# A change to a kernel

A Trainium2 kernel in raw Bass. Each change is traced through the code before it is run; then its result is given, and at the end why.

## The inputs

From the reference program:

~~~python
kernel_name = 'mk_flamingo_gated_d4_seqx_r8_118cc3'
~~~

The reference program's inputs, by name, type and shape:

~~~text
x: float32 [32, 64, 128]
ctx_768: float32 [32, 64, 96]
g_xattn: float32 [4]
g_ffn: float32 [4]
L0_xattn_W_d2v: float32 [128, 96]
L0_xattn_b_d2v: float32 [128]
L0_xattn_W_img: float32 [128, 128]
L0_xattn_b_img: float32 [128]
L0_xattn_W_txt: float32 [128, 128]
L0_xattn_b_txt: float32 [128]
L0_xattn_W_att0: float32 [64, 128]
L0_xattn_b_att0: float32 [64]
L0_xattn_W_att1: float32 [64, 128]
L0_xattn_b_att1: float32 [64]
L0_xattn_W_f1: float32 [512, 256]
L0_xattn_b_f1: float32 [512]
L0_xattn_W_f2: float32 [128, 512]
L0_xattn_b_f2: float32 [128]
L0_ffn_w_gate: float32 [384, 128]
L0_ffn_w_up: float32 [384, 128]
L0_ffn_w_down: float32 [128, 384]
L1_xattn_W_Q: float32 [128, 128]
L1_xattn_W_K: float32 [96, 128]
L1_xattn_W_V: float32 [96, 128]
L1_xattn_W_O: float32 [128, 128]
L1_xattn_ln_lat_g: float32 [128]
L1_xattn_ln_lat_b: float32 [128]
L1_xattn_ln_in_g: float32 [96]
L1_xattn_ln_in_b: float32 [96]
L1_ffn_switch_w: float32 [128, 8]
L1_ffn_switch_b: float32 [8]
L1_ffn_w1: float32 [8, 128, 512]
L1_ffn_b1: float32 [8, 512]
L1_ffn_w2: float32 [8, 512, 128]
L1_ffn_b2: float32 [8, 128]
L2_xattn_Wq: float32 [128, 128]
L2_xattn_bq: float32 [128]
L2_xattn_Wk: float32 [96, 128]
L2_xattn_bk: float32 [128]
L2_xattn_Wv: float32 [96, 128]
L2_xattn_bv: float32 [128]
L2_xattn_Wo: float32 [128, 128]
L2_xattn_bo: float32 [128]
L2_ffn_ln1_g: float32 [128]
L2_ffn_ln1_b: float32 [128]
L2_ffn_attn_w: float32 [128, 128]
L2_ffn_ln2_g: float32 [128]
L2_ffn_ln2_b: float32 [128]
L2_ffn_gate_w: float32 [8, 128]
L2_ffn_gate_proj: float32 [8, 512, 128]
L2_ffn_up_proj: float32 [8, 512, 128]
L2_ffn_down_proj: float32 [8, 128, 512]
L3_xattn_Wq: float32 [128, 1024]
L3_xattn_Wk: float32 [96, 1024]
L3_xattn_Wv: float32 [96, 1024]
L3_xattn_Wo: float32 [1024, 128]
L3_xattn_bo: float32 [128]
L3_ffn_gate_w: float32 [128, 8]
L3_ffn_gate_b: float32 [8]
L3_ffn_w1: float32 [8, 128, 512]
L3_ffn_b1: float32 [8, 512]
L3_ffn_w2: float32 [8, 512, 128]
L3_ffn_b2: float32 [8, 128]
~~~

## The kernel

This version passes the check below. Parts that the changes do not touch are left out, as marked.

~~~python
from contextlib import ExitStack
import numpy as np
import concourse.bass as bass
from concourse import mybir
F32 = mybir.dt.float32
# ... lines 6 to 11 stand in the diff
RED = bass.bass_isa.ReduceOp
P = 128
B, S, D, C = 32, 64, 128, 96
T = B * S
NT = T // P
# ... lines 17 to 19 left out
NC = T // CH
E = 8
F = 512
NF = F // P
# ... lines 24 to 28 left out
ARENA = TABLE + 3 * E * F
MAGIC = 1.5 * 2.0 ** 23
TOPK = {1: 1, 2: 2, 3: 2}
NQ = {l: -(-(TOPK[l] * NT + E - 1) // 4) * 4 for l in TOPK}
QB = {l: sum(NQ[m] for m in TOPK if m < l) for l in TOPK}
HMM = {1: 1, 2: 2, 3: 1}
HB = {l: sum(NQ[m] * HMM[m] for m in TOPK if m < l) for l in TOPK}
KB = {l: sum(TOPK[m] for m in TOPK if m < l) for l in TOPK}
# ... lines 37 to 42 stand in the diff
    def __init__(self, eng, sem, default):
        self.eng, self.sem, self.default = eng, sem, default
        self.base, self.n, self.pending = {}, {}, []
    def __call__(self, ins, name=None, by=1):
        name = name or self.default
        ins.then_inc(self.sem(name), by)
        self.add(name, by)
        return ins
    def add(self, name, by):
# ... lines 52 to 54 left out
    def wait(self):
        for name in self.pending:
            self.eng.wait_ge(self.sem(name), self.base.get(name, 0) + self.n[name])
        self.pending = []
    def enter(self, i, steps):
        self.outer, self.steps = dict(self.n), steps
        for name, k in steps.items():
            self.base[name] = self.n.get(name, 0) + i * k
            self.n[name] = 0
    def leave(self, turns):
        for name, k in self.steps.items():
            assert self.n[name] == k, (name, self.n[name], k)
            self.n[name] = self.outer.get(name, 0) + turns * k
        self.base, self.pending = {}, list(self.steps)
def flamingo_kernel(nc, a, out, last=2 * LAYERS):
    ctx = ExitStack()
    with ctx:
        def sb(name, shape, dt=F32):
            return ctx.enter_context(nc.sbuf_tensor(name, shape, dt))
        sems = {}
        def sem(name):
            if name not in sems:
                sems[name] = ctx.enter_context(nc.semaphore(name))
            return sems[name]
        ps = ctx.enter_context(nc.psum_tensor("ps", [P, 8, CH], F32))
        ident = sb("ident", [P, P])
        identb = sb("identb", [P, P], BF16)
        ones = sb("ones", [1, P])
        headmask = {1: sb("headmask1", [P, 2]), 2: sb("headmask2", [P, 4])}
        gates = sb("gates", [P, 8])
        invcount = sb("invcount", [P, 7])
        before = sb("before", [P, P], BF16)
# ... lines 87 to 92 stand in the diff
        x = sb("x", [P, NT, D])
        xh = sb("xh", [P, NT, D])
        xnT = sb("xnT", [P, T])
        ctxT = sb("ctxT", [C, T])
        ctxnT = sb("ctxnT", [C, T])
# ... lines 98 to 104 left out
        def view(lo, n, p=P):
            return arena[0:p, lo:lo + n]
# ... lines 107 to 148 left out
        oh1 = sb("oh1", [P, NT, E])
        oh2 = sb("oh2", [P, NT, E])
        ohb = sb("ohb", [P, NT * E], BF16)
        tmpe = sb("tmpe", [P, NT, E])
# ... lines 153 to 160 stand in the diff
        idle = sb("idle", [P, 32])
# ... lines 162 to 169 stand in the diff
        def table(l):
            return view(TABLE, E * WE[l]).rearrange("p (e n) -> p e n", e=E)
        hT = view(0, 1024).rearrange("p (u f t) -> p u f t", u=2, f=NF)
# ... lines 173 to 180 stand in the diff
        def _(sp):
            def load(dst, src, s):
                loads[s.name] = loads.get(s.name, 0) + 1
                sp.dma_start(dst, src, allow_slow_non_contiguous=True).then_inc(s, 16)
            cr = a["ctx_768"].rearrange("b s d -> (b s) d").rearrange("(j p) d -> p j d", p=P)
            load(view(0, NT * C).rearrange("p (j d) -> p j d", d=C), cr, sem("loaded_ctx"))
            for i, nm in enumerate(("w_gate", "w_up")):
                load(wff[:, 3 * i:3 * i + 3, :], a["L0_ffn_" + nm].rearrange("(c p) n -> p c n", p=P), sem("loaded_wff"))
            load(wff[:, 6:9, :], a["L0_ffn_w_down"].rearrange("p (c n) -> p c n", c=3), sem("loaded_wff"))
# ... lines 190 to 192 left out
            for i, nm in enumerate(("b_d2v", "b_img", "b_txt")):
                load(bias0[:, i:i + 1], col(a["L0_xattn_" + nm]), w)
            for i, nm in enumerate(("L0_xattn_b_att0", "L0_xattn_b_att1")):
                for h in range(2):
                    load(bias0[64 * h:64 * h + 64, 3 + i:4 + i], col(a[nm]), w)
                    load(batt[:, i, 64 * h:64 * h + 64], a[nm].rearrange("(o n) -> o n", o=1).partition_broadcast(P), w)
            load(bias0[:, 5:9], a["L0_xattn_b_f1"].rearrange("(f p) -> p f", p=P), w)
            load(bf2[:, :], a["L0_xattn_b_f2"].rearrange("(o n) -> o n", o=1).partition_broadcast(P), w)
            load(gates[:, 0:4], a["g_xattn"].rearrange("(o n) -> o n", o=1).partition_broadcast(P), w)
            load(gates[:, 4:8], a["g_ffn"].rearrange("(o n) -> o n", o=1).partition_broadcast(P), w)
            r = sem("loaded_rest")
            load(wq[1][:, :], a["L1_xattn_W_Q"], r)
            load(wk[1][:, :], a["L1_xattn_W_K"], r)
            load(wv[1][:, :], a["L1_xattn_W_V"], r)
            load(wo[1][:, 0, :], a["L1_xattn_W_O"], r)
            for i, nm in enumerate(("L1_xattn_ln_lat_g", "L1_xattn_ln_lat_b")):
                load(lng[:, i:i + 1], col(a[nm]), r)
            for i, nm in enumerate(("L1_xattn_ln_in_g", "L1_xattn_ln_in_b")):
                load(lng[0:C, 2 + i:3 + i], col(a[nm]), r)
            for i, nm in enumerate(("ln1_g", "ln1_b", "ln2_g", "ln2_b")):
                load(lng[:, 4 + i:5 + i], col(a["L2_ffn_" + nm]), r)
            for l in (2, 3):
                load(wq[l][:, :], a[f"L{l}_xattn_Wq"], r)
                load(wk[l][:, :], a[f"L{l}_xattn_Wk"], r)
                load(wv[l][:, :], a[f"L{l}_xattn_Wv"], r)
                load(wo[l][:, :, :], a[f"L{l}_xattn_Wo"].rearrange("(c p) n -> p c n", p=P), r)
            load(bqk[:, 0:1], col(a["L2_xattn_bq"]), r)
            load(bqk[:, 1:2], col(a["L2_xattn_bk"]), r)
            row = lambda v: v.rearrange("(o n) -> o n", o=1)
            load(bv2[:, :], col(a["L2_xattn_bv"]), r)
            load(rows[:, 0, :], row(a["L2_xattn_bo"]), r)
            load(rows[:, 1, :], row(a["L3_xattn_bo"]), r)
            load(gw[1][:, :], a["L1_ffn_switch_w"], r)
            load(gw[3][:, :], a["L3_ffn_gate_w"], r)
            load(gwn[:, :], a["L2_ffn_gate_w"], r)
            load(gb[:, 0, :], row(a["L1_ffn_switch_b"]).partition_broadcast(P), r)
# ... lines 229 to 236 stand in the diff
                t, par = table(l), sem("loaded_experts")
# ... lines 238 to 244 stand in the diff
                            load(t[:, e, F * i:F * i + F].rearrange("p (f n) -> p f n", n=P),
                                 a["L2_ffn_" + nm][e].rearrange("(f k) n -> k f n", k=P), par)
                    load(t[:, :, 2 * F:3 * F], a["L2_ffn_down_proj"].rearrange("e k n -> k e n"), par)
# ... lines 248 to 286 stand in the diff
        N_PAR.update({l: N_PAR.get(l, 0) for l in TOPK})
        N_W0, N_B0, N_REST = 9, loads[sem("loaded_b0").name], loads[sem("loaded_rest").name]
        ctok = view(0, NT * C).rearrange("p (j d) -> p j d", d=C)
        qctx = view(1536, 768).bitcast(BF16).rearrange("p (j d) -> p j d", d=C)
        rnd = view(2304, 2048)
        qT = view(4352, 1024).bitcast(BF16)
        qtok = view(5376, 1024).bitcast(BF16).rearrange("p (j d) -> p j d", d=D)
# ... lines 294 to 296 left out
        ktok = [view(14592 + 2048 * i, 2048).rearrange("p (j d) -> p j d", d=D) for i in range(2)]
# ... lines 298 to 304 left out
        h0 = view(10496, 8192).rearrange("p (f t) -> p f t", f=NF)
        qh = view(0, 4096).bitcast(BF16).rearrange("p (f t) -> p f t", f=NF)
        up0 = view(0, NI * T).rearrange("p (f t) -> p f t", f=NI)
        gate0 = view(6144, NI * T).rearrange("p (f t) -> p f t", f=NI)
        sig0 = view(12288, NI * T).rearrange("p (f t) -> p f t", f=NI)
# ... lines 310 to 352 left out
        def _(g):
            own = Own(g, sem, "gp_own")
            own(g.memset(ident[:, :], 0.0))
            own(g.memset(ones[:, :], 1.0))
            own(g.memset(onesb[:, :], 1.0))
            own(g.memset(zero[:, :], 0.0))
            own(g.memset(magic[:, :], MAGIC))
# ... lines 360 to 365 stand in the diff
            for e in range(E):
                own(g.memset(rank[:, e:e + 1], float(E - e)))
            own.wait()
            own(g.affine_select(out=ident[:, :], in_=ident[:, :], compare_op=ALU.not_equal, fill=1.0, base=0,
                                pattern=[[-1, P]], channel_multiplier=1))
            own(g.affine_select(out=before[:, :], in_=onesb[:, :], compare_op=ALU.is_gt, fill=0.0, base=0,
# ... lines 372 to 377 stand in the diff
            sum_rows()
            n_max = 6 + (5 if last >= 2 else 0)
            for k in range(n_max):
                g.wait_ge(sem("amaxp_ready"), k + 1)
                g.partition_all_reduce(amaxg[:, :], amaxp[:, :], P, RED.max).then_inc(sem("amaxg_ready"), 1)
            for l in (1, 2, 3):
                if last < 2 * l + 1:
                    continue
                src = ctxnT if l == 1 else ctxT
                g.wait_ge(sem("norm_feature"), NC * (3 if l == 1 else 1) + 0)
                g.wait_ge(sem("att_open"), l)
                if l != 3:
                    g.memset(att(l)["v_all"], 0.0).then_inc(sem("v_cleared"), 1)
                with g.Fori(0, NG) as i:
                    g.wait_ge(sem(f"v_mm_{l}"), 4 * i + 4 if l == 3 else i + 1)
# ... lines 393 to 410 stand in the diff
            k_norm = [0]
            k_max = [0]
            def statistics(src, tiles):
                for j in tiles:
                    own(v.bn_stats(bst[:, j, :], src[:, j, :]))
            def normalise(src, width, kind, outs, done=0):
                statistics(src, range(done, NT))
# ... lines 418 to 422 left out
                v.tensor_scalar(st1[:, :], mv[:, :, 1], EPS, None, ALU.add).then_inc(sem("var_ready"), 1)
# ... lines 424 to 427 left out
                if kind != "one":
# ... lines 429 to 432 left out
                    v.tensor_scalar(st1[:, :], rstd2[:, :], EPS, None, ALU.add).then_inc(sem("var_ready"), 1)
# ... lines 434 to 439 left out
                for j in range(NT):
                    if kind == "both":
                        own(v.tensor_scalar(outs[1][:, j, :], src[:, j, :], mv[:, j, 0:1], rstd[:, j:j + 1],
                                            ALU.subtract, ALU.mult))
                    v.tensor_scalar(outs[0][:, j, :], src[:, j, :], mv[:, j, 0:1], last_r[:, j:j + 1],
                                    ALU.subtract, ALU.mult).then_inc(sem("norm_ready"), 1)
                k_norm[0] += 1
            def scale_from(parts, floor, levels):
                own.wait()
                v.tensor_reduce(amaxp[:, :], parts, AX.X, ALU.max, apply_absolute_value=True).then_inc(sem("amaxp_ready"), 1)
# ... lines 450 to 458 left out
            def quantise(dst, src, scratch):
# ... lines 460 to 473 left out
            v.sem_inc(sem("wsum_ready"), 1)
# ... lines 475 to 488 left out
            v.sem_inc(sem("q0_ready"), 1)
# ... lines 490 to 504 left out
            v.sem_inc(sem("wff_ready"), 1)
# ... lines 506 to 511 left out
            v.sem_inc(sem("qctx_ready"), 1)
# ... lines 513 to 517 left out
            v.wait_ge(sem("norm_ready"), 2 * NT)
# ... lines 519 to 523 left out
            v.sem_inc(sem("qtok_ready"), 1)
            def chunk_maxima(buf, name, base=0, n=NC):
                for c in range(n):
                    v.wait_ge(sem(name), base + c + 1)
# ... lines 528 to 534 left out
            v.sem_inc(sem("qT_ready"), 1)
# ... lines 536 to 544 left out
            v.sem_inc(sem("qT_ready"), 1)
# ... lines 546 to 554 left out
            for r in range(2):
                for u in range(2):
                    lo = 8 * u
# ... lines 558 to 562 left out
                    v.tensor_tensor(pr, sp_, smax[:, lo:lo + 8].unsqueeze(2).to_broadcast([P, 8, S]),
                                    ALU.subtract).then_inc(sem("s0_sub"), 1)
                for u in range(2):
                    lo = 8 * u
# ... lines 567 to 589 left out
            v.sem_inc(sem("qT_ready"), 1)
# ... lines 591 to 602 left out
            for f in range(NF):
# ... lines 604 to 606 left out
                v.tensor_scalar(qh[:, f, :], h0[:, f, :], MAGIC, None, ALU.subtract).then_inc(sem("qh_ready"), 1)
# ... lines 608 to 618 left out
            def finish():
                own.wait()
                v.sem_inc(sem("x_final"), 1)
# ... lines 622 to 624 left out
            v.wait_ge(sem("norm_ready"), 3 * NT)
# ... lines 626 to 637 left out
            v.sem_inc(sem("xq_ready"), 1)
            flat = lambda b: b[:, :, :].rearrange("p f t -> p (f t)")
            for w, buf in ((0, gate0), (1, up0)):
# ... lines 641 to 646 left out
                if w:
                    v.sem_inc(sem("scale_ready"), 1)
# ... lines 649 to 660 left out
            v.sem_inc(sem("scale_ready"), 1)
# ... lines 662 to 668 left out
            v.sem_inc(sem("scale_ready"), 1)
# ... lines 670 to 674 left out
            def attention(l):
# ... lines 676 to 763 left out
                v.sem_inc(sem(f"x_added_{l}"), 1)
                own.add(f"x_added_{l}", 1)
                v.sem_inc(sem(f"s_sub_{l}"), 2)
                own.add(f"s_sub_{l}", 2)
                if l == 2:
                    v.tensor_copy(bvs[:, :], bv2[:, 0:1].to_broadcast([P, P])).then_inc(sem("bvs_ready"), 1)
# ... lines 770 to 801 left out
            def experts(l):
                bc = lambda q: q[:, :].unsqueeze(2).to_broadcast([P, NT, E])
# ... lines 804 to 810 left out
                else:
                    own(v.tensor_tensor(lg[:, :, :], logits, gb[:, l // 2, :].unsqueeze(1).to_broadcast([P, NT, E]), ALU.add))
                own.wait()
                one_hot(oh1, lg, v1)
                if l == 1:
                    v.tensor_copy(ohb[:, :], flat(oh1)).then_inc(sem("choice_ready"), 1)
                    v.tensor_tensor(tmpe[:, :, :], lg[:, :, :], bc(v1), ALU.subtract).then_inc(sem("route_sub"), 1)
                    v.wait_ge(sem("route_exp"), 1)
                    own(v.tensor_reduce(v2[:, :], tmpe[:, :, :], AX.X, ALU.add))
# ... lines 820 to 824 left out
                else:
                    own(v.scalar_tensor_tensor(tmpe[:, :, :], oh1[:, :, :], -3.0e38, lg[:, :, :], ALU.mult, ALU.add))
                    own.wait()
                    one_hot(oh2, tmpe, v2)
                    v.tensor_tensor(ohb[:, :], flat(oh1), flat(oh2), ALU.add).then_inc(sem("choice_ready"), 1)
                    v.tensor_tensor(v3[:, :], v2[:, :], v1[:, :], ALU.subtract).then_inc(sem("route_sub"), 1)
                    v.wait_ge(sem("route_exp"), l)
                    own(v.tensor_scalar(v1[:, :], v3[:, :], 1.0, None, ALU.add))
# ... lines 833 to 840 left out
                own(v.tensor_scalar(tiles_a[:, E:], ps[:, 5, 0:E], 1.0 / P, 63.5 / P, ALU.mult, ALU.add))
                own.wait()
                own(v.tensor_scalar(tiles_a[:, E:], tiles_a[:, E:], MAGIC, None, ALU.add))
                own.wait()
                own(v.tensor_scalar(tiles_a[:, E:], tiles_a[:, E:], MAGIC, None, ALU.subtract))
                for k, (dst, src) in enumerate(((tiles_b, tiles_a), (tiles_a, tiles_b), (tiles_b, tiles_a))):
                    own.wait()
                    own(v.tensor_tensor(dst[:, E:], src[:, E:], src[:, E - 2 ** k:2 * E - 2 ** k], ALU.add))
                own.wait()
                first = tiles_b[:, E - 1:2 * E - 1]
                own(v.tensor_scalar(firstrow[:, :], first, float(P), None, ALU.mult))
# ... lines 852 to 866 stand in the diff
                own(v.tensor_reduce(expert_f[:, 0:nq], reached[:, 0:nq, :], AX.X, ALU.add))
                own.wait()
                own(v.tensor_scalar(expert_of[:, 0:nq], expert_f[:, 0:nq], 1.0, None, ALU.subtract))
                own.wait()
                def stage(i, s_):
                    e = v.value_load(expert_of[0:1, 4 * i + s_:4 * i + s_ + 1] if isinstance(i, int) else
                                     expert_of[0:1, bass.ds(4 * i + s_, 1)], min_val=0, max_val=E - 1)
# ... lines 874 to 890 stand in the diff
                        if not (final and s_ >= 2):
                            stage(i, s_ + 2)
                        if l == 2:
                            v.wait_ge(sem("h_mm"), 8 * i + (HB[l] + 2 * s_ + 2))
                            v.wait_ge(sem("silu_ready"), 4 * i + (s_ + 1))
                            v.tensor_tensor(hT[:, s_ % 2, :, :].rearrange("p f t -> p (f t)"), sg[:, s_ % 2, :], ps[:, 2 + s_ % 2, :], ALU.mult
# ... lines 897 to 899 left out
                v.wait_ge(sem("loaded_experts"), 16 * N_PAR[l])
                if l == 1:
                    v.sem_inc(sem("y_taken"), 2)
                if l == 2:
# ... lines 904 to 916 stand in the diff
                            own(v.scalar_tensor_tensor(x[:, j, :], ytok[:, k, j, :], w[:, j:j + 1], x[:, j, :],
                                                       ALU.mult, ALU.add))
                    if n < 3:
                        own.wait()
                        statistics(x, range(4 * n, 4 * n + 4))
                own.wait()
            for l in (1, 2, 3):
                normalise(x, D, "two" if l == 1 else "one", [xh], NT - 4)
                v.sem_inc(sem("att_open"), 1)
# ... lines 926 to 928 left out
                if l != 2:
                    normalise(x, D, "one", [xh], NT - 2)
                else:
                    normalise(x, D, "both", [xh, hres], NT - 2)
                    own.wait()
                    for c in range(NC):
                        v.wait_ge(sem("attw_mm"), c + 1)
                        own(v.tensor_tensor(hres[:, 4 * c:4 * c + 4, :], hres[:, 4 * c:4 * c + 4, :],
                                            ps[:, 4 + c % 2, :].rearrange("p (j d) -> p j d", d=D), ALU.add), "hres_ready")
                    own.wait()
                    own(v.scalar_tensor_tensor(x[:, :, :], hres[:, :, :], gates[:, 6:7], x[:, :, :], ALU.mult, ALU.add))
                    normalise(hres, D, "one", [xh])
# ... lines 941 to 944 left out
        def _(s):
# ... lines 946 to 949 left out
            def fetch_table(fn):
                s.activation(idle[:, k_idle[0]:k_idle[0] + 1], ident[:, 0:1], fn)
                k_idle[0] += 1
            def deviations(kind="one"):
                fetch_table(ACT.Sqrt)
                for _ in range(SQRTS[kind]):
# ... lines 956 to 958 left out
            def to_feature(dst, w=P, g=None, b=None):
                m = m_tr[0]
                for c in range(NC):
                    s.wait_ge(sem("norm_T"), NC * m + c + 1)
                    o, i_ = dst[0:w, CH * c:CH * c + CH], ps[0:w, c % 2, :]
# ... lines 964 to 969 left out
            def fetch_weight(dst, src):
                s.dma_start(dst, src, allow_slow_non_contiguous=True).then_inc(sem("loaded_w0"), 16)
# ... lines 972 to 986 left out
            for n in range(3):
                s.wait_ge(sem("q0_T"), n + 1)
                k = min(8, 17 - 8 * n)
                src = ps[:, n, :].bitcast(BF16).rearrange("p (k n) -> p k n", n=P)
                if n == 0:
                    own(s.copy(q0T[0:C, 0, :], src[0:C, 0, :]))
                    s.copy(q0T[:, 1:8, :], src[:, 1:8, :]).then_inc(sem("q0T_ready"), 1)
                else:
                    s.copy(q0T[:, 8 * n:8 * n + k, :], src[:, 0:k, :]).then_inc(sem("q0T_ready"), 1)
# ... lines 996 to 1006 left out
            def linear(base, name, dst, sc, bi, banks=4):
                for c in range(NC):
                    s.wait_ge(sem("lin0"), base + c + 1)
# ... lines 1010 to 1023 left out
            s.sem_inc(sem("act0_ready"), NC)
# ... lines 1025 to 1067 left out
            def attention(l):
# ... lines 1069 to 1096 left out
                def values(i):
                    if l == 3:
                        for j in range(4):
                            s.wait_ge(sem(f"v_mm_{l}"), 4 * i + (j + 5))
                            s.copy(t["v"][:, j // 2, 512 * (j % 2):512 * (j % 2) + 512], ps[:, 7 - j % 2, :]
                                   ).then_inc(sem(f"v_ready_{l}"), 1)
                        return
                    s.wait_ge(sem(f"v_mm_{l}"), i + 2)
                    dh = P // HEADS[l]
                    for c in range(2):
                        r = slice(64 * c, 64 * c + 64)
                        ins = s.copy(t["v_own"][r, :, :, 32 * c:32 * c + dh],
                                     ps[r, 7, 0:GT].rearrange("p (b j d) -> p b j d", b=8, d=dh))
                    ins.then_inc(sem(f"v_ready_{l}"), 1)
# ... lines 1111 to 1149 left out
                if l != 3:
                    s.wait_ge(sem("v_cleared"), l)
                    s.sem_inc(sem(f"o_other_{l}"), 2)
# ... lines 1153 to 1155 left out
                with s.Fori(0, NG - 1) as i:
                    group(i, True)
                group(NG - 1, False)
            def experts(l):
# ... lines 1160 to 1165 left out
                if l == 2:
                    t = table(l)
                    for n in range(3 * E):
                        s.wait_ge(sem("wexp_T"), n + 1)
                        s.copy(t[:, n // 3, F * (n % 3):F * (n % 3) + F], ps[:, n % 4, :]).then_inc(sem("wexpT_ready"), 1)
                fn = ACT.Gelu_apprx_tanh if l == 1 else ACT.Relu
                def operand(i, s_):
                    s.wait_ge(sem("xq_T"), 4 * i + (QB[l] + s_ + 1))
                    o, src = xqT[:, s_ % 2, :], ps[:, 6 + s_ % 2, 0:P]
                    if l == 2:
                        ins = s.activation(o, src, ACT.Identity, bias=lng[:, 7:8], scale=lng[:, 6:7])
                    else:
                        ins = s.copy(o, src)
                    ins.then_inc(sem("xqT_ready"), 1)
                def hidden(i, s_):
                    if l == 2:
# ... lines 1182 to 1188 stand in the diff
                                     ).then_inc(sem("hidden_ready"), 1)
                fetch_table(fn if l != 2 else ACT.Silu)
                operand(0, 0)
                turns = NQ[l] // 4
# ... lines 1193 to 1197 left out
                with s.Fori(0, turns - 1) as i:
                    turn(i)
                turn(turns - 1, final=True)
# ... lines 1201 to 1225 left out
        def _(t_):
# ... lines 1227 to 1229 left out
            def tiles_T(src, w, wait, feature):
                m = m_tr[0]
                for c in range(NC):
                    if c >= 2:
                        pe.wait_ge(sem("norm_feature"), feature + c - 1)
                    for k in range(4):
                        j = 4 * c + k
                        if wait:
                            pe.wait_ge(sem("norm_ready"), NT * k_norm[0] + j + 1)
# ... lines 1239 to 1245 left out
            for n in range(17):
                src = q0[:, 0:96] if n == 0 else q0[:, 96 + 128 * (n - 1):96 + 128 * n]
# ... lines 1248 to 1273 left out
            for c in range(NC):
                if c >= 2:
                    pe.wait_ge(sem("norm_feature"), NC + 2 * (c - 1))
                for k in range(4):
                    j = 4 * c + k
                    pe.wait_ge(sem("norm_ready"), j + 1)
# ... lines 1280 to 1363 left out
            pe.wait_ge(sem("qh_ready"), NF)
            pe.wait_ge(sem("h0_ready"), NF * NC)
# ... lines 1366 to 1393 left out
            def attention(l):
# ... lines 1395 to 1398 left out
                def apart():
                    pe.sem_inc(sem("waited"), 1)
# ... lines 1401 to 1446 left out
                def scores(i, u):
# ... lines 1448 to 1452 left out
                    if l != 3:
                        r = 32 * u
                        for c in range(2):
                            for hh in range(2):
                                lo = S * (2 * hh + c)
# ... lines 1458 to 1460 left out
                    else:
                        r = 64 * (u % 2)
                        for c in range(2):
                            for k in range(4):
                                ch = 4 * (u // 2) + k
                                for hh in range(2):
                                    lo = S * (2 * hh + c)
# ... lines 1468 to 1478 left out
                def values(i, u):
                    pe.wait_ge(sem("pT_ready"), UNITS * i + (UB[l] + u + 1))
                    if l != 3:
                        pe.wait_ge(sem(f"o_other_{l}"), UNITS * i + (u + 1))
                        for hh in range(2):
                            for k in range(sub):
                                ins = pe.matmul(ps[0:64, 4 + u % 2, S * hh:S * hh + S],
                                                t["v"][:, 4 * hh + u, 64 * k:64 * k + 64],
                                                t["pt"][:, u % 2, k, S * hh:S * hh + S], start=(k == 0), stop=(k == sub - 1))
                        ins.then_inc(sem(f"av_mm_{l}"), 1)
                        return
                    apart()
                    for hh in range(2):
                        for k in range(sub):
                            for c in range(2):
                                r = 64 * c
                                pt = t["pt"][r:r + 64, u % 2, k, 64 * hh:64 * hh + 64]
                                h = 2 * (4 * (u // 2) + k) + u % 2
                                q = 64 * (u % 2)
                                o = ps[q:q + 64, 4 + c, P * k + S * hh:P * k + S * hh + S]
                                ins = pe.matmul(o, t["v"][r:r + 64, hh, d * h:d * h + d], pt, start=True, stop=True)
                    if u % 2:
                        ins.then_inc(sem(f"av_mm_{l}"), 1)
# ... lines 1502 to 1515 left out
                def group(i, first=False, more=True):
# ... lines 1517 to 1522 left out
                    values(i, 0)
# ... lines 1524 to 1527 left out
                    values(i, 1)
# ... lines 1529 to 1534 left out
                    values(i, 2)
# ... lines 1536 to 1538 left out
                    values(i, 3)
# ... lines 1540 to 1552 left out
                with pe.Fori(1, NG - 1) as i:
                    group(i)
                group(NG - 1, more=False)
                project_out(NG - 1)
            def experts(l):
                for j in range(NT):
# ... lines 1559 to 1564 stand in the diff
                for j in range(1, NT):
                    pe.matmul(ps[:, 6, E * j:w], onesb[:, :], ohb[:, 0:w - E * j], start=False, stop=(j == NT - 1))
                for j in range(NT):
# ... lines 1568 to 1583 stand in the diff
                def hidden(i, s_):
                    pe.wait_ge(sem("xqT_ready"), 4 * i + (QB[l] + s_ + 1))
                    pe.wait_ge(sem("w_staged"), 4 * i + (QB[l] + s_ + 1))
                    for m in range(2 if l == 2 else 1):
                        for f in range(NF):
                            lo = F * m + P * f
                            ins = pe.matmul(ps[:, 2 * m + s_ % 2, P * f:P * f + P], wst[:, s_ % 4, lo:lo + P],
# ... lines 1591 to 1604 stand in the diff
                    for s_ in range(4):
                        if not (final and s_ == 3):
                            load_T(i, s_ + 1)
                        hidden(i, s_)
# ... lines 1609 to 1612 left out
                turns = NQ[l] // 4
                with pe.Fori(1, turns - 1) as i:
                    turn(i)
                turn(turns - 1, final=True)
                output(turns - 1, 3)
            for l in (1, 2, 3):
# ... lines 1619 to 1623 left out
                if l == 2:
                    pe.transpose(ps[:, 7, 0:P], attw[:, :], ident[:, :])
                    pe.transpose(ps[:, 7, P:P + E], gwn[:, :], ident[0:E, 0:E]).then_inc(sem("prep2_T"), 1)
# ... lines 1627 to 1639 left out
_OUTS = [((B, S, D), "float32")]
def kernel(**inputs):
# ... lines 1642 to 1647 left out
    for name, value in inputs.items():
        arr = _np.ascontiguousarray(value)
        arrays[f"in_{name}"] = arr
        args[name] = nc.dram_tensor(f"in_{name}", arr.shape, _mybir.dt.from_np(arr.dtype), kind="ExternalInput").ap()
    shape, dtype = _OUTS[0]
    out = nc.dram_tensor("out_0", shape, _mybir.dt.from_np(_np.dtype(dtype)), kind="ExternalOutput").ap()
# ... lines 1654 to 1656 left out
~~~

## The check

Each version is built for the chip and then run in the instruction-level simulator with its race detector on. The run must end, and the outputs must be finite and agree with the reference within bounds. A version can fail by a data race, a semaphore race, a deadlock, NaN or inf, wrong values, a read of memory that it has not written, or a refusal by the build. The simulator fills memory that was never written with NaN and refuses most reads of bytes that still belong to an earlier tile.

## Change 1, to the kernel above

~~~diff
--- before.py
+++ after.py
@@ -6,6 +6,7 @@
 BF16 = mybir.dt.bfloat16
 I32 = mybir.dt.int32
 U32 = mybir.dt.uint32
+F16 = mybir.dt.float16
 ALU = mybir.AluOpType
 ACT = mybir.ActivationFunctionType
 AX = mybir.AxisListType
@@ -37,6 +38,10 @@
 GB = {l: NG * (l - 1) for l in TOPK}
 UB = {l: 4 * GB[l] for l in TOPK}
 WE = {1: 2 * F + D + NF, 2: 3 * F, 3: 2 * F + D + NF}
+WS = {1: F + D + NF, 2: 2 * F, 3: F + D + NF}
+NORMS = {1: 5, 2: 8, 3: 10}
+NQM = max(NQ.values())
+DUMP = 2 * T
 UNITS = 4
 LAYERS = 4
 class Own:
@@ -87,6 +92,12 @@
         onesb = sb("onesb", [P, P], BF16)
         zero = sb("zero", [P, D])
         magic = sb("magic", [P, 1])
+        ramp_i = sb("ramp_i", [P, P], I32)
+        ramp = sb("ramp", [P, P], F16)
+        token_i = sb("token_i", [P, NT], I32)
+        token = sb("token", [P, 2, NT], F16)
+        spare_i = sb("spare_i", [P, NQM], I32)
+        spare = sb("spare", [P, NQM])
         tile_i = sb("tile_i", [1, max(NQ.values())], I32)
         tile_f = sb("tile_f", [1, max(NQ.values())])
         rank = sb("rank", [P, E])
@@ -153,8 +164,15 @@
         tiles_a = sb("tiles_a", [P, 2 * E])
         tiles_b = sb("tiles_b", [P, 2 * E])
         firstrow = sb("firstrow", [P, E])
-        rowf = sb("rowf", [P, NT])
-        row = sb("row", [P, 2, NT], U32)
+        rowf = sb("rowf", [P, 2, NT])
+        tile_f32 = sb("tile_f32", [P, 2, NT])
+        tile_of = sb("tile_of", [P, 2, NT], F16)
+        place_of = sb("place_of", [P, 2, NT], F16)
+        second = sb("second", [P, NQM])
+        source = sb("source", [P, NQM])
+        unused = sb("unused", [P, NQM])
+        row_in = sb("row_in", [P, NQM], U32)
+        row_out = sb("row_out", [P, NQM], U32)
         reached = sb("reached", [1, max(NQ.values()), E])
         expert_f = sb("expert_f", [1, max(NQ.values())])
         expert_of = sb("expert_of", [1, max(NQ.values())], I32)
@@ -162,8 +180,8 @@
         v1 = sb("v1", [P, NT])
         v2 = sb("v2", [P, NT])
         v3 = sb("v3", [P, NT])
-        sorted_x = nc.dram_tensor("sorted_x", (max(NQ.values()) * P, D), F32, kind="Internal").ap()
-        sorted_y = nc.dram_tensor("sorted_y", (max(NQ.values()) * P, D), F32, kind="Internal").ap()
+        rows_x = nc.dram_tensor("rows_x", (DUMP + NQM * P, D), F32, kind="Internal").ap()
+        rows_y = nc.dram_tensor("rows_y", (DUMP + NQM * P, D), F32, kind="Internal").ap()
         loads = {}
         N_PAR = {}
         block = ctx.enter_context(nc.Block())
@@ -173,8 +191,11 @@
         sg = view(1024, 1024).rearrange("p (u t) -> p u t", u=2)
         xq = view(2048, 512).rearrange("p (s d) -> p s d", s=4)
         xqT = view(2560, 256).rearrange("p (u t) -> p u t", u=2)
-        wst = view(2816, 4 * 3 * F).rearrange("p (s n) -> p s n", s=4)
-        yall = view(8960, max(NQ.values()) * D).rearrange("p (q d) -> p q d", d=D)
+        wst = view(2816, 4 * 2 * F).rearrange("p (s n) -> p s n", s=4)
+        yq = view(6912, 4 * D).rearrange("p (s d) -> p s d", s=4)
+        place_hot = view(8960, 2 * NT * P // 2).bitcast(F16).rearrange("p (k j r) -> p k j r", k=2, j=NT)
+        tile_hot = view(11008, 2 * NT * NQM // 2).bitcast(F16)
+        tile_token = view(11648, 2 * NT * NQM // 2).bitcast(F16)
         ytok = view(8960, 2 * NT * D).rearrange("p (k j d) -> p k j d", k=2, d=D)
         hres = view(0, 2048).rearrange("p (j d) -> p j d", d=D)
         @block.sync
@@ -229,8 +250,8 @@
             load(gb[:, 1, :], row(a["L3_ffn_gate_b"]).partition_broadcast(P), r)
             load(attw[:, :], a["L2_ffn_attn_w"], r)
             sp.wait_ge(sem("constants"), 1)
-            load(sorted_x.rearrange("(q p) d -> p q d", p=P), zero[:, :].unsqueeze(1).to_broadcast([P, max(NQ.values()), D]),
-                 sem("sorted_cleared"))
+            load(rows_x[DUMP:DUMP + NQM * P, :].rearrange("(q p) d -> p q d", p=P),
+                 zero[:, :].unsqueeze(1).to_broadcast([P, NQM, D]), sem("spare_cleared"))
             for l in (1, 2, 3):
                 if last < 2 * l + 2:
                     continue
@@ -238,7 +259,7 @@
                 if l == 1:
                     sp.wait_ge(sem("att_open"), 1)
                 else:
-                    sp.wait_ge(sem("w_staged"), QB[l])
+                    sp.wait_ge(sem("y_mm"), QB[l])
                 if l == 2:
                     for i, nm in enumerate(("gate_proj", "up_proj")):
                         for e in range(E):
@@ -248,39 +269,23 @@
                 else:
                     load(t[:, :, 0:F], a[f"L{l}_ffn_w1"].rearrange("e k n -> k e n"), par)
                     for e in range(E):
-                        load(t[:, e, F:2 * F].rearrange("p (f n) -> p f n", n=P),
+                        load(t[:, e, WS[l]:WS[l] + F].rearrange("p (f n) -> p f n", n=P),
                              a[f"L{l}_ffn_w2"][e].rearrange("(f k) n -> k f n", k=P), par)
-                    load(t[:, :, 2 * F:2 * F + D], a[f"L{l}_ffn_b2"].partition_broadcast(P), par)
+                    load(t[:, :, F:F + D], a[f"L{l}_ffn_b2"].partition_broadcast(P), par)
                     for e in range(E):
-                        load(t[:, e, 2 * F + D:2 * F + D + NF],
+                        load(t[:, e, F + D:F + D + NF],
                              a[f"L{l}_ffn_b1"][e].rearrange("(f p) -> p f", p=P), par)
                 N_PAR[l] = loads[par.name]
-                def load_tile(i, s_):
-                    rows_ = sorted_x[bass.ds((4 * i + s_) * P, P), :] if not isinstance(i, int) else \
-                        sorted_x[(4 * i + s_) * P:(4 * i + s_ + 1) * P, :]
-                    sp.dma_start(xq[:, s_, :], rows_).then_inc(sem(f"xq_loaded{s_}"), 16)
-                def store_tiles(i):
-                    sp.wait_ge(sem("y_taken"), QB[l] + 4 * i + 6)
-                    if isinstance(i, int):
-                        dst, src = sorted_y[4 * i * P:4 * (i + 1) * P, :], yall[:, 4 * i:4 * i + 4, :]
-                    else:
-                        dst, src = sorted_y[bass.ds(i * 4 * P, 4 * P), :], yall[:, bass.ds(4 * i, 4), :]
-                    sp.dma_start(dst.rearrange("(q p) d -> p q d", p=P), src).then_inc(sem("y_stored"), 16)
-                turns = NQ[l] // 4
-                sp.wait_ge(sem("scattered"), 16 * NT * (KB[l] + TOPK[l]))
+                sp.wait_ge(sem("norm_ready"), NT * NORMS[l])
+                sp.dma_start(rows_x[0:T, :].rearrange("(j p) d -> p j d", p=P), xh[:, :, :]).then_inc(sem("x_stored"), 16)
                 for s_ in range(4):
-                    load_tile(0, s_)
-                for i in (1,):
-                    for s_ in range(4):
-                        sp.wait_ge(sem("xq_T"), QB[l] + 4 * i + s_ - 3)
-                        load_tile(i, s_)
-                with sp.Fori(2, turns) as i:
-                    for s_ in range(4):
-                        sp.wait_ge(sem("xq_T"), 4 * i + (QB[l] + s_ - 3))
-                        load_tile(i, s_)
-                    store_tiles(i - 2)
-                store_tiles(turns - 2)
-                store_tiles(turns - 1)
+                    sp.wait_ge(sem(f"y_scattered{s_}"), 16 * (QB[l] + NQ[l]) // 4)
+                for n in range(4):
+                    for k in range(TOPK[l]):
+                        lo = T * k + 4 * P * n
+                        sp.dma_start(ytok[:, k, 4 * n:4 * n + 4, :],
+                                     rows_y[lo:lo + 4 * P, :].rearrange("(j p) d -> p j d", p=P)
+                                     ).then_inc(sem(f"y_loaded{n}"), 16)
             sp.wait_ge(sem("x_final"), 1)
             sp.dma_start(out.rearrange("b s d -> (b s) d").rearrange("(j p) d -> p j d", p=P), x[:, :, :]).then_inc(sem("stored"), 16)
             sp.wait_ge(sem("stored"), 16)
@@ -360,6 +365,9 @@
             own(g.memset(tiles_a[:, :], 0.0))
             own(g.memset(tiles_b[:, :], 0.0))
             own(g.iota(tile_i[:, :], pattern=[[1, max(NQ.values())]], base=0, channel_multiplier=0))
+            own(g.iota(ramp_i[:, :], pattern=[[1, P]], base=0, channel_multiplier=0))
+            own(g.iota(token_i[:, :], pattern=[[P, NT]], base=1, channel_multiplier=1))
+            own(g.iota(spare_i[:, :], pattern=[[P, NQM]], base=DUMP + 1, channel_multiplier=1))
             for i, n in ((0, COUNT0[0]), (1, COUNT0[1]), (5, COUNT0[5]), (6, COUNT0[6])):
                 w = 4 if i == 1 else 1
                 own(g.memset(invcount[:, i:i + w], 1.0 / n))
@@ -372,6 +380,12 @@
                                 pattern=[[1, P]], channel_multiplier=-1))
             own.wait()
             own(g.tensor_copy(identb[:, :], ident[:, :]), "constants")
+            own(g.tensor_copy(ramp[:, :], ramp_i[:, :]))
+            own(g.tensor_copy(token[:, 0, :], token_i[:, :]))
+            own(g.tensor_scalar(token[:, 1, :], token_i[:, :], -1.0, None, ALU.mult))
+            own(g.tensor_copy(spare[:, :], spare_i[:, :]))
+            own.wait()
+            g.sem_inc(sem("slot_constants"), 1)
             def sum_rows():
                 g.wait_ge(sem("wsum_ready"), 1)
                 g.partition_all_reduce(wtot[:, :], wsum[:, :], P, RED.add).then_inc(sem("wtot_ready"), 1)
@@ -393,18 +407,25 @@
                     g.tensor_copy(ctxs[:, :], src[:, bass.ds(i * GT, GT)]).then_inc(sem("ctx_staged"), 1)
                 if last < 2 * l + 2:
                     continue
+                def gather_tile(q):
+                    if q >= 4:
+                        g.wait_ge(sem("xq_T"), QB[l] + q - 3)
+                    g.indirect_dma_start(xq[:, q % 4, :], None, rows_x, bass.IndirectOffsetOnAxis(row_in[:, q:q + 1], 0)
+                                         ).then_inc(sem(f"xq_loaded{q % 4}"), 16)
+                def scatter_tile(q):
+                    g.wait_ge(sem("y_taken"), QB[l] + q + 3)
+                    g.indirect_dma_start(rows_y, bass.IndirectOffsetOnAxis(row_out[:, q:q + 1], 0), yq[:, q % 4, :], None
+                                         ).then_inc(sem(f"y_scattered{q % 4}"), 16)
                 if l == 1:
-                    g.wait_ge(sem("sorted_cleared"), 16)
-                for k in range(TOPK[l]):
-                    g.wait_ge(sem("row_ready"), KB[l] + k + 1)
-                    for j in range(NT):
-                        g.indirect_dma_start(sorted_x, bass.IndirectOffsetOnAxis(row[:, k, j:j + 1], 0), xh[:, j, :], None
-                                             ).then_inc(sem("scattered"), 16)
-                g.wait_ge(sem("y_stored"), 16 * (QB[l] + NQ[l]) // 4)
-                for j in range(NT):
-                    for k in range(TOPK[l]):
-                        g.indirect_dma_start(ytok[:, k, j, :], None, sorted_y[0:NQ[l] * P, :], bass.IndirectOffsetOnAxis(row[:, k, j:j + 1], 0)
-                                             ).then_inc(sem(f"gathered{j // 4}"), 16)
+                    g.wait_ge(sem("spare_cleared"), 16)
+                g.wait_ge(sem("x_stored"), 16 * l)
+                g.wait_ge(sem("slots_ready"), l)
+                for q in range(4):
+                    gather_tile(q)
+                for q in range(NQ[l]):
+                    if q + 4 < NQ[l]:
+                        gather_tile(q + 4)
+                    scatter_tile(q)
         @block.vector
         def _(v):
             own = Own(v, sem, "vec_own")
@@ -852,15 +873,37 @@
                 own.wait()
                 own(v.tensor_tensor(tmpe[:, :, :], ps[:, 6, 0:NT * E].rearrange("p (j e) -> p j e", e=E),
                                     firstrow[:, :].unsqueeze(1).to_broadcast([P, NT, E]), ALU.add))
-                for k, oh in enumerate((oh1, oh2)[:TOPK[l]]):
-                    own.wait()
+                nk, nq = TOPK[l], NQ[l]
+                own.wait()
+                for k, oh in enumerate((oh1, oh2)[:nk]):
                     own(v.tensor_tensor(oh[:, :, :], oh[:, :, :], tmpe[:, :, :], ALU.mult))
-                    own.wait()
-                    own(v.tensor_reduce(rowf[:, :], oh[:, :, :], AX.X, ALU.add))
-                    own.wait()
-                    v.tensor_copy(row[:, k, :], rowf[:, :]).then_inc(sem("row_ready"), 1)
-                    v.wait_ge(sem("row_ready"), KB[l] + k + 1)
-                nq = NQ[l]
+                own.wait()
+                for k, oh in enumerate((oh1, oh2)[:nk]):
+                    own(v.tensor_reduce(rowf[:, k, :], oh[:, :, :], AX.X, ALU.add))
+                own.wait()
+                own(v.tensor_scalar(tile_f32[:, 0:nk, :], rowf[:, 0:nk, :], 1.0 / P, -63.5 / P, ALU.mult, ALU.add))
+                own.wait()
+                own(v.tensor_scalar(tile_of[:, 0:nk, :], tile_f32[:, 0:nk, :], MAGIC, MAGIC, ALU.add, ALU.subtract))
+                own.wait()
+                own(v.scalar_tensor_tensor(place_of[:, 0:nk, :], tile_of[:, 0:nk, :], -float(P), rowf[:, 0:nk, :],
+                                           ALU.mult, ALU.add))
+                hot = tile_hot[:, 0:nk * NT * nq].rearrange("p (m q) -> p m q", q=nq)
+                tok = tile_token[:, 0:nk * NT * nq].rearrange("p (m q) -> p m q", q=nq)
+                m = nk * NT
+                if l == 1:
+                    v.wait_ge(sem("slot_constants"), 1)
+                own(v.tensor_tensor(hot, tile_of[:, 0:nk, :].rearrange("p k j -> p (k j)").unsqueeze(2).to_broadcast([P, m, nq]),
+                                    ramp[:, 0:nq].unsqueeze(1).to_broadcast([P, m, nq]), ALU.is_equal))
+                own.wait()
+                own(v.tensor_tensor(tok, hot, token[:, 0:nk, :].rearrange("p k j -> p (k j)").unsqueeze(2).to_broadcast([P, m, nq]),
+                                    ALU.mult))
+                own.wait()
+                for c in range(4):
+                    for k in range(nk):
+                        v.tensor_tensor(place_hot[:, k, 4 * c:4 * c + 4, :],
+                                        place_of[:, k, 4 * c:4 * c + 4].unsqueeze(2).to_broadcast([P, 4, P]),
+                                        ramp[:, :].unsqueeze(1).to_broadcast([P, 4, P]), ALU.is_equal
+                                        ).then_inc(sem("places_hot"), 1)
                 own(v.tensor_tensor(reached[:, 0:nq, :], tile_f[:, 0:nq].unsqueeze(2).to_broadcast([1, nq, E]),
                                     tiles_b[0:1, E - 1:2 * E - 1].unsqueeze(1).to_broadcast([1, nq, E]), ALU.is_ge))
                 own.wait()
@@ -874,17 +917,18 @@
                     if not (isinstance(i, int) and 4 * i + s_ < 4):
                         v.wait_ge(sem("y_mm"), 4 * i + (QB[l] + s_ - 3))
                         v.wait_ge(sem("y_taken"), 4 * i + (QB[l] + s_ - 1))
-                    v.tensor_copy(wst[:, s_ % 4, 0:WE[l]].unsqueeze(1), table(l)[:, bass.ds(e, 1), :]
+                    v.tensor_copy(wst[:, s_ % 4, 0:WS[l]].unsqueeze(1), table(l)[:, bass.ds(e, 1), 0:WS[l]]
                                   ).then_inc(sem("w_staged"), 1)
                 def take_output(i, s_):
                     v.wait_ge(sem("y_mm"), 4 * i + (QB[l] + s_ + 1))
-                    y = yall[:, 4 * i + s_, :] if isinstance(i, int) else \
-                        yall[:, bass.ds(4 * i + s_, 1), :].rearrange("p o d -> p (o d)")
+                    if not (isinstance(i, int) and 4 * i + s_ < 4):
+                        v.wait_ge(sem(f"y_scattered{s_ % 4}"), 16 * (i + (QB[l] // 4 + s_ // 4)))
+                    y = yq[:, s_ % 4, :]
                     src = ps[:, 4 + s_ % 2, 0:P]
                     if l == 2:
                         ins = v.tensor_copy(y, src)
                     else:
-                        ins = v.tensor_tensor(y, src, wst[:, s_ % 4, 2 * F:2 * F + D], ALU.add)
+                        ins = v.tensor_tensor(y, src, wst[:, s_ % 4, F:F + D], ALU.add)
                     ins.then_inc(sem("y_taken"), 1)
                 def turn(i, first=False, final=False):
                     for s_ in range(4):
@@ -904,13 +948,27 @@
                     v.wait_ge(sem("wexpT_ready"), 3 * E)
                 stage(0, 0)
                 stage(0, 1)
+                v.wait_ge(sem("slots_mm"), l)
+                slot_token = ps[:, 4, 0:nq]
+                own(v.tensor_scalar(second[:, 0:nq], slot_token, 0.0, float(T), ALU.is_lt, ALU.mult))
+                own(v.scalar_tensor_tensor(source[:, 0:nq], slot_token, -1.0, slot_token, ALU.mult, ALU.max))
+                own(v.scalar_tensor_tensor(unused[:, 0:nq], slot_token, 0.0, spare[:, 0:nq], ALU.is_equal, ALU.mult))
+                own.wait()
+                own(v.scalar_tensor_tensor(source[:, 0:nq], source[:, 0:nq], -1.0, unused[:, 0:nq], ALU.add, ALU.add))
+                own.wait()
+                own(v.tensor_copy(row_in[:, 0:nq], source[:, 0:nq]))
+                own(v.tensor_tensor(second[:, 0:nq], second[:, 0:nq], source[:, 0:nq], ALU.add))
+                own.wait()
+                own(v.tensor_copy(row_out[:, 0:nq], second[:, 0:nq]))
+                own.wait()
+                v.sem_inc(sem("slots_ready"), 1)
                 turn(0, first=True)
                 with v.Fori(1, nq // 4 - 1) as i:
                     turn(i)
                 turn(nq // 4 - 1, final=True)
                 take_output(nq // 4 - 1, 3)
                 for n in range(4):
-                    v.wait_ge(sem(f"gathered{n}"), 16 * 4 * (KB[l] + TOPK[l]))
+                    v.wait_ge(sem(f"y_loaded{n}"), 16 * (KB[l] + TOPK[l]))
                     for k, w in enumerate(weights):
                         own.wait()
                         for j in range(4 * n, 4 * n + 4):
@@ -1182,7 +1240,7 @@
                         s.wait_ge(sem("h_mm"), 8 * i + (HB[l] + 2 * s_ + 1))
                         s.activation(sg[:, s_ % 2, :], ps[:, s_ % 2, :], ACT.Silu).then_inc(sem("silu_ready"), 1)
                         return
-                    b1 = wst[:, s_ % 4, 2 * F + D:2 * F + D + NF]
+                    b1 = wst[:, s_ % 4, F + D:F + D + NF]
                     s.wait_ge(sem("h_mm"), 4 * i + (HB[l] + s_ + 1))
                     for f in range(NF):
                         s.activation(hT[:, s_ % 2, f, :], ps[:, s_ % 2, P * f:P * f + P], fn, bias=b1[:, f:f + 1]
@@ -1559,6 +1617,18 @@
                     o = ps[:, 7, E * j:E * j + E]
                     ins = pe.matmul(o, xnT[:, P * j:P * j + P], gw[l][:, :], start=True, stop=True)
                 ins.then_inc(sem("logits"), 1)
+                def expert_weights_T(lo_n, hi_n):
+                    t = table(2)
+                    for n in range(lo_n, hi_n):
+                        if n >= 4:
+                            pe.wait_ge(sem("wexpT_ready"), n - 3)
+                        for f in range(NF):
+                            lo = F * (n % 3) + P * f
+                            ins = pe.transpose(ps[:, n % 4, P * f:P * f + P], t[:, n // 3, lo:lo + P], ident[:, :])
+                        ins.then_inc(sem("wexp_T"), 1)
+                if l == 2:
+                    pe.wait_ge(sem("loaded_experts"), 16 * N_PAR[l])
+                    expert_weights_T(0, 8)
                 pe.wait_ge(sem("choice_ready"), l)
                 w = NT * E
                 pe.matmul(ps[:, 6, 0:w], before[:, :], ohb[:, :], start=True, stop=False)
@@ -1568,16 +1638,21 @@
                     ins = pe.matmul(ps[:, 5, 0:E], onesb[:, :], ohb[:, E * j:E * j + E], start=(j == 0), stop=(j == NT - 1))
                 ins.then_inc(sem("places_mm"), 1)
                 if l == 2:
-                    t = table(l)
+                    expert_weights_T(8, 16)
+                nk, nq = TOPK[l], NQ[l]
+                tok = tile_token[:, 0:nk * NT * nq].rearrange("p (k j q) -> p k j q", k=nk, j=NT)
+                for c in range(4):
+                    pe.wait_ge(sem("places_hot"), 4 * KB[l] + nk * (c + 1))
+                    for k in range(nk):
+                        for j in range(4 * c, 4 * c + 4):
+                            ins = pe.matmul(ps[:, 4, 0:nq], place_hot[:, k, j, :], tok[:, k, j, :],
+                                            start=(j == 0 and k == 0), stop=(j == NT - 1 and k == nk - 1))
+                ins.then_inc(sem("slots_mm"), 1)
+                if l == 2:
+                    expert_weights_T(16, 24)
+                    pe.wait_ge(sem("wexpT_ready"), 3 * E)
+                else:
                     pe.wait_ge(sem("loaded_experts"), 16 * N_PAR[l])
-                    for n in range(3 * E):
-                        if n >= 4:
-                            pe.wait_ge(sem("wexpT_ready"), n - 3)
-                        for f in range(NF):
-                            lo = F * (n % 3) + P * f
-                            ins = pe.transpose(ps[:, n % 4, P * f:P * f + P], t[:, n // 3, lo:lo + P], ident[:, :])
-                        ins.then_inc(sem("wexp_T"), 1)
-                    pe.wait_ge(sem("wexpT_ready"), 3 * E)
                 def load_T(i, s_):
                     pe.wait_ge(sem(f"xq_loaded{s_ % 4}"), 16 * (i + (QB[l] // 4 + s_ // 4 + 1)))
                     pe.transpose(ps[:, 6 + s_ % 2, 0:P], xq[:, s_ % 4, :], ident[:, :]).then_inc(sem("xq_T"), 1)
@@ -1591,14 +1666,16 @@
                                             xqT[:, s_ % 2, :], start=True, stop=True)
                         ins.then_inc(sem("h_mm"), 1)
                 def output(i, s_):
+                    e = pe.value_load(expert_of[0:1, 4 * i + s_:4 * i + s_ + 1] if isinstance(i, int) else
+                                      expert_of[0:1, bass.ds(4 * i + s_, 1)], min_val=0, max_val=E - 1)
                     pe.wait_ge(sem("y_taken"), 4 * i + (QB[l] + s_ + 1))
                     if l == 2:
                         pe.wait_ge(sem("gated_ready"), 4 * i + (s_ + 1))
                     else:
                         pe.wait_ge(sem("hidden_ready"), 16 * i + (4 * s_ + 4 + (0 if l == 1 else 4 * NQ[1])))
-                    lo = 2 * F if l == 2 else F
+                    w2 = table(l)[:, bass.ds(e, 1), WS[l]:WS[l] + F].rearrange("p o n -> p (o n)")
                     for f in range(NF):
-                        ins = pe.matmul(ps[:, 4 + s_ % 2, 0:P], hT[:, s_ % 2, f, :], wst[:, s_ % 4, lo + P * f:lo + P * f + P],
+                        ins = pe.matmul(ps[:, 4 + s_ % 2, 0:P], hT[:, s_ % 2, f, :], w2[:, P * f:P * f + P],
                                         start=(f == 0), stop=(f == NF - 1))
                     ins.then_inc(sem("y_mm"), 1)
                 def turn(i, first=False, final=False):
~~~

### Trace

1. Hunks in order.
- Constants: `F16`, `WS`, `NORMS`, `NQM`, `DUMP`.
- SBUF tensors: `ramp`, `token`, `spare`, `tile_of`, `place_of`, `row_in`, `row_out` and others. DRAM `rows_x`, `rows_y` replace `sorted_x`, `sorted_y`.
- Arena views: narrower `wst`, new `yq`, `place_hot`, `tile_hot`, `tile_token`.
- Sync: clears spare rows, waits on `y_mm` before reloading the table, new table layout, stores `xh`, loads `ytok` after `y_scattered*`.
- GpSimd: iotas, `slot_constants`, per-tile gather and scatter.
- Vector: one-hot slot encoding, `stage` copies `WS[l]` columns, `take_output` writes `yq`, slot decode from bank 4, waits on `y_loaded*`.
- Scalar: `b1` offset.
- Tensor: split weight transposes, slot matmul into bank 4, `output` takes `w2` from the table through `pe.value_load`.

2. Numbers. T = 2048, NT = 16, DUMP = 4096. NQ: (16+7 = 23 → 24), (32+7 = 39 → 40), 40; NQM = 40. QB = 0, 24, 64. KB = 0, 1, 3. WS = 644, 1024, 644. WE[1] = 1156 = WS[1] + F, and WE[2] = 1536 = WS[2] + F, so the `w2` slice ends exactly at the end of an expert's row.

3. Do the views overlap? `wst` spans 2816..6912, `yq` 6912..7424, `place_hot` 8960..11008, `tile_hot` 11008..11648, `tile_token` 11648..12288. `ytok` spans 8960..13056 and covers the last three. Its loads follow `y_scattered*`, which follow `y_taken`, `y_mm` and hence the slot matmul, since matmuls complete in program order on TensorE. The next layer's `hot` writes follow the vector reads of `ytok` by a whole attention phase of waits. The old `yall` began at 8960 as well. The attention views are in lines left out.

4. Slot arithmetic. For row r = 128q + p, r/128 − 63.5/128 = q + (p − 63.5)/128, within ±0.496 of q. Adding and subtracting `MAGIC` in two ALU stages rounds to q, the vector ALU being fp32. `place_of` = r − 128q lies in 0..127. `token` holds 128j + p + 1, from 1 to 2048, all exact in fp16, negated for k = 1. Each slot receives one nonzero product, so PSUM holds ±(token+1) or 0. `source` = |slot| − 1 + `unused`; an empty slot gives DUMP + 128q + p, at most 4096 + 5119, inside the cleared rows. `row_out` adds T for second choices. All scatter indices are unique, and every row that `ytok` loads is written.

5. Vector ordering in the new block. `hot` reads `tile_of`, waited on before `place_of`. The `own.wait()` after `hot` also covers `place_of`; the one after `tok` precedes the `place_hot` writes, so `places_hot` implies `tok` is complete. `places_hot` gains 4·nk per layer: at l = 2 the base is 4 and the waits are 6, 8, 10, 12, matching c-outer, k-inner order. One engine increments it, so no other increment can meet these waits.

6. Bank 4. Can `output(0, 0)` overwrite `slot_token` early? It waits on `hidden_ready` or `gated_ready`, downstream of `xq_T`, the gather, and `slots_ready`, which follows an `own.wait()` over all three reads. The slot matmul itself waits on `places_hot`, after the `hres` reads of banks 4 and 5 at l = 2. Vector's reads of banks 5 and 6 are complete before `places_hot` too. `start` is set once per group. For l = 2, ScalarE copies banks 0 to 3 only, disjoint from 4 to 7.

7. Early `expert_weights_T(0, 8)`. It writes banks 0 to 3 after the logits matmul, which needs the normalised `xnT` and so follows attention. The scalar copy loop sits after lines 1160 to 1165, which are left out and presumably produce `route_exp`. A cycle? `route_sub` needs only `choice_ready`-stage vector work on the logits; vector then waits for `route_exp`, which needs nothing from the transposes. Transposes 4 to 7 wait on copies 0 to 3, which the scalar queue reaches after the exponent. `places_mm` comes later and vector waits for it without blocking the scalar engine. The printed lines show no cycle.

8. Sync order. `x_stored` is issued after the table loads and `norm_ready` ≥ 16·NORMS. Normalisations: `3 * NT` waits appear in layer 0, consistent with three there; l = 1 adds two (5), l = 2 three (8), l = 3 two (10). `NORMS` agrees. The next write of `xh` follows the experts phase, which depends on `x_stored` through the gathers. The next store to `rows_x` follows the sync wait on `y_scattered*`, downstream of every gather's completion wait in `load_T`.

9. Gather and scatter counts. `gather_tile(q)` waits `xq_T` ≥ QB + q − 3, the transpose of tile q − 4 in the same slot. One DMA per slot semaphore is in flight. `scatter_tile(q)` waits `y_taken` ≥ QB + q + 3: with the initial 2, take q brings it to exactly that. `take_output` for tile t = 4i + s_ waits 16·(QB/4 + i), the scatter of t − 4: for l = 2, t = 4, the value is 16·7, six from layer 1 plus one. Queue order gather(q+4), scatter(q): gather(q+4) needs transpose q; take q needs scatter q − 4, issued earlier. No cycle. The call site in lines 897 to 899 is left out; with `s_ = -1`, `s_ // 4 = -1` and slot 3 give tile 4i − 5, which is right. Sync's final values are 16·6, 16·16, 16·26.

10. Table lifetime. PE now reads the table, and the reload waits `y_mm` ≥ QB[l], the last output matmul of the prior layer, which is also downstream of every `stage` copy. PE waits on `loaded_experts` or `wexpT_ready` before reading. Ordered.

11. `pe.value_load(expert_of)`. The write is waited on by vector before `stage`; PE has waited on `w_staged` in `hidden` for this tile or an earlier one of the layer. The next layer's rewrite comes after `y_loaded*`, downstream of `y_mm`, which is incremented by matmuls using `e`. Ordered both ways.

12. Legality. `w2` is the moving operand with a register-held start; the stationary `hT` stays static. On whether TensorE accepts this, or how many registers the unrolled `value_load` calls may use, the Trainium skill does not say; this stays open. The fp16 matmul writes fp32 PSUM with N ≤ 40. GpSimd touches no PSUM. In the decode, `scalar_tensor_tensor(source[:, 0:nq], slot_token, -1.0, slot_token, ALU.mult, ALU.max)` has `slot_token = ps[:, 4, 0:nq]` as both tensor inputs. The Trainium skill, "PSUM — Partial Sum Buffer", states that a VectorE instruction may take at most one tensor input from PSUM, and that the chip reads a second as zeros without error. The operand pair breaks a hardware rule. Were it to run as the chip does, `source` would be max(−slot, 0): every first-choice slot gives 0 − 1 = −1, a wrong row index. The neighbours `second` and `unused` each read PSUM once and are legal.

13. Weighing. Counts, lifetimes and ordering close in steps 3 to 11. The one certain fault is the two-PSUM-input instruction of step 12, present in layers 1 to 3 and met when the kernel is built, ahead of any run. The register-offset matmul operand points to the same outcome if refused. Wrong indices are the fallback only if the instruction is accepted. The forecast is refusal by the build.

Verdict before the run: the build refuses it (chance of passing: 22 in 100).

### Result

The version was refused by the build.

~~~text
AssertionError: scalar_tensor_tensor: in0 and in1 cannot both be in PSUM; an instruction reads at most one non-scalar input from PSUM (copy one to SBUF first)
  line 1731, in kernel: flamingo_kernel(nc, args, out)
  line 429, in flamingo_kernel: @block.vector
  line 999, in _: experts(l)
  line 954, in experts: own(v.scalar_tensor_tensor(source[:, 0:nq], slot_token, -1.0, slot_token, ALU.mult, ALU.max))
~~~

## Trying a fix

Step 12 found this fault: at line 954 `slot_token`, a view of `ps` bank 4, is both in0 and in1 of the `scalar_tensor_tensor` that writes `source`. One operand has to come from SBUF; copying into `source` first adds no tensor. The neighbouring reads are legal.

~~~diff
--- before.py
+++ after.py
@@ -952,6 +952,8 @@
                 slot_token = ps[:, 4, 0:nq]
                 own(v.tensor_scalar(second[:, 0:nq], slot_token, 0.0, float(T), ALU.is_lt, ALU.mult))
-                own(v.scalar_tensor_tensor(source[:, 0:nq], slot_token, -1.0, slot_token, ALU.mult, ALU.max))
+                own(v.tensor_copy(source[:, 0:nq], slot_token))
                 own(v.scalar_tensor_tensor(unused[:, 0:nq], slot_token, 0.0, spare[:, 0:nq], ALU.is_equal, ALU.mult))
+                own.wait()
+                own(v.scalar_tensor_tensor(source[:, 0:nq], source[:, 0:nq], -1.0, source[:, 0:nq], ALU.mult, ALU.max))
                 own.wait()
                 own(v.scalar_tensor_tensor(source[:, 0:nq], source[:, 0:nq], -1.0, unused[:, 0:nq], ALU.add, ALU.add))
~~~

The maximum now takes both inputs from SBUF, after a wait on the copy, and gives the same |slot|. All three reads of bank 4 still finish before `slots_ready`. `Own` counts the extra instruction outside any loop. The Tensor block is built after the Vector block, so a refusal of `pe.value_load` or of the register-held `w2` may still show, as may an overlap in an arena view on left-out lines. Chance of passing: 70 in 100.

The patched version passed the check.

The run confirms that the patch cures the fault, and that the build takes the `pe.value_load` calls and the register-held `w2`, the risks the forecast named; the patched version was not run on a chip. The change is kept whole. The price is one Vector copy and one more `own.wait()`. Pointing `slot_token` at an SBUF copy for all its readers would serve as well, with one more tensor.

## Why change 1 failed

A VectorE instruction may take at most one tensor input from PSUM. The Trainium skill, "PSUM — Partial Sum Buffer", states this, and the build enforces it. Before the change no slot decode existed: `row` was copied from `rowf`, both in SBUF, and the bank 6 input in the write of `tmpe` was paired with `firstrow` in SBUF.

On a chip. The build refuses this version, so no program exists and nothing reaches a chip.

The trace in hindsight. The forecast of a refusal was right, and step 12 decided it.

Step 12 left open whether a register-held start on `w2` and the `pe.value_load` calls are accepted. The first build stopped at the Vector instruction, before the Tensor block. The patched version keeps both and passed, so the build accepts them. Step 13 spoke of the register-held operand only for the case that it is refused, and that case did not arise.

Steps 3, 7, 8 and 9 rested partly on left-out lines: the attention views, the producer of `route_exp`, the count of three normalisations in layer 0, and the call site of `take_output`. The patch touches none of these, and the patched version ran to its end with no race, deadlock or wrong value reported. That agrees with their conclusions under this check, without showing the left-out lines.

To carry over. When a change adds a VectorE instruction that reads PSUM, or moves an input of one there, resolve each operand name to its memory and count the tensor inputs in PSUM; pointer scalars do not count. One name used as both `in0` and `in1`, as in max(−x, x), counts as two.
